# A change to a kernel

A Trainium2 kernel in Tile for eight cores. Each change is traced through the code before it is run; then its result is given, and at the end why.

## The inputs

From the reference program:

~~~python
kernel_name = 'mk_sandwich_d1_jaxref_r4_ddfb4d'
~~~

The reference program's inputs, by name, type and shape, before any split over the cores:

~~~text
L0_attn_hidden_states: bfloat16 [16, 512, 256]
L0_attn_ln_gamma: bfloat16 [256]
L0_attn_ln_beta: bfloat16 [256]
L0_attn_W_qkv: bfloat16 [768, 256]
L0_attn_b_qkv: bfloat16 [768]
L0_attn_W_out: bfloat16 [256, 256]
L0_attn_b_out: bfloat16 [256]
L0_ffn_router_kernel_DE: bfloat16 [256, 8]
L0_ffn_kernel_gating_EDF: bfloat16 [8, 256, 512]
L0_ffn_kernel_up_EDF: bfloat16 [8, 256, 512]
L0_ffn_kernel_down_EFD: bfloat16 [8, 512, 256]
~~~

## The kernel

This version passes the check below. Parts that the changes do not touch are left out, as marked.

~~~python
from contextlib import ExitStack
import concourse.bass as bass
from concourse import mybir
from concourse.masks import make_identity, make_upper_triangular
F = mybir.ActivationFunctionType
A = mybir.AluOpType
BF = mybir.dt.bfloat16
F32 = mybir.dt.float32
I32 = mybir.dt.int32
X = mybir.AxisListType.X
ET = mybir.EngineType
PSUM = bass.MemoryType.PSUM
CAP = 128
SLOTS = 8 * CAP
EPS = 1e-5
SAFE = 310.0
def input_shard_spec():
    return {"L0_attn_hidden_states": (("core_a", "core_b", "hbm"), None, None)}
def rsqrt(nc, pool, v, n, name):
    sh = pool.tile([128, n], I32, name=name + "_sh")
    y = pool.tile([128, n], F32, name=name + "_y")
    t = pool.tile([128, n], F32, name=name + "_t")
    nc.vector.tensor_single_scalar(sh[:], v.bitcast(I32), 1, A.arith_shift_right)
    nc.vector.tensor_scalar(y[:].bitcast(I32), sh[:], -1.0, float(0x5F3759DF), A.mult, A.add)
    for _ in range(2):
        nc.vector.tensor_tensor(t[:], y[:], y[:], A.mult)
        nc.vector.scalar_tensor_tensor(t[:], t[:], -0.5, v, A.mult, A.mult)
        nc.vector.scalar_tensor_tensor(y[:], t[:], 1.5, y[:], A.add, A.mult)
    return y
U = "step of a chain on one engine"
def wait(n):
    for _ in range(n):
        yield
def weave(streams):
    left = [[iter(s), n, 0] for s, n in streams]
    while left:
        one = min(left, key=lambda z: (z[2] + 1) / z[1])
        try:
            next(one[0])
            one[2] += 1
        except StopIteration:
            left.remove(one)
def kernel(tc, ins, outs):
    nc = tc.nc
    x_in = ins["L0_attn_hidden_states"]
    out = outs[0]
    with ExitStack() as es:
        cst = es.enter_context(tc.tile_pool(name="cst", bufs=1))
        wk = es.enter_context(tc.tile_pool(name="wk", bufs=2))
        pp = es.enter_context(tc.tile_pool(name="pp", bufs=1, space=PSUM))
        def ps(tag, bufs, shape, dt=F32):
            return pp.tile(shape, dt, tag=tag, bufs=bufs, name=tag)
        def rot(shape, dt=F32):
            n = 1
            for k in shape[1:]:
                n *= k
            w = 1024 if dt == F32 else 2048
            whole = ps("s", 3, [128, w], dt)
            t = whole[:, 0:n]
            if len(shape) == 3:
                t = t.rearrange("p (a b) -> p a b", a=shape[1])
            elif len(shape) == 4:
                t = t.rearrange("p (a b c) -> p a b c", a=shape[1], b=shape[2])
            return t
# ... lines 65 to 67 left out
        x = cst.tile([128, 8, 256], BF, name="x")
        xf = x_in.rearrange("b s h -> (b s) h").rearrange("(t p) h -> p t h", p=128)
        wq = cst.tile([128, 6, 256], BF, name="wq")
# ... lines 71 to 74 left out
        idb = cst.tile([128, 128], BF, name="idb")
        make_identity(nc, idb[:])
        io = cst.tile([128, 1], I32, name="io")
        nc.gpsimd.iota(io[:], pattern=[[0, 1]], base=0, channel_multiplier=1)
        idf = cst.tile([128, 128], F32, name="idf")
        make_identity(nc, idf[:])
        ones = cst.tile([1, 128], BF, name="ones")
        nc.gpsimd.memset(ones[:], 1.0)
        gb = cst.tile([128, 2, 2], BF, name="gb")
        bqp = cst.tile([128, 8], BF, name="bqp")
        bv = cst.tile([128, 2], BF, name="bv")
        rt = cst.tile([128, 2, 8], BF, name="rt")
        bo = cst.tile([1, 256], BF, name="bo")
        nc.vector.memset(bqp[:], 0.0)
        bqv = ins["L0_attn_b_qkv"]
        with nc.allow_non_contiguous_dma(reason="small vectors"):
# ... lines 91 to 100 left out
        wo = cst.tile([128, 2, 256], BF, name="wo")
        nc.sync.dma_start(out=wo[:], in_=ins["L0_attn_W_out"].rearrange("(t p) h -> p t h", p=128))
        wg = cst.tile([128, 8, 2, 512], BF, name="wg")
        wu = cst.tile([128, 8, 2, 512], BF, name="wu")
        wd = cst.tile([128, 8, 4, 256], BF, name="wd")
# ... lines 106 to 109 left out
        io2 = cst.tile([128, 1], I32, name="io2")
        nc.vector.tensor_single_scalar(io2[:], io[:], 31, A.bitwise_and)
        bko = cst.tile([128, 1], F32, name="bko")
        nc.vector.tensor_scalar(bko[:], io2[:], 16.0, None, A.is_equal)
        grp = cst.tile([128, 1], I32, name="grp")
        nc.vector.tensor_single_scalar(grp[:], io[:], 5, A.arith_shift_right)
        low = cst.tile([128, 1], F32, name="low")
        nc.vector.tensor_scalar(low[:], io2[:], 16.0, None, A.is_lt)
        sel = cst.tile([128, 32], BF, name="sel")
        nc.vector.memset(sel[:], 0.0)
        for g in range(4):
            nc.vector.tensor_scalar(sel[:, g : g + 1], grp[:], float(g), low[:, 0:1], A.is_equal, A.mult)
        zero = cst.tile([128, 256], BF, name="zero")
        nc.gpsimd.memset(zero[:], 0.0)
        upper = cst.tile([128, 128], BF, name="upper")
        make_upper_triangular(nc, upper[:], 1.0, diag=False)
        onesq = cst.tile([128, 128], BF, name="onesq")
        nc.gpsimd.memset(onesq[:], 1.0)
        iot8 = cst.tile([128, 8], F32, name="iot8")
        nc.gpsimd.iota(iot8[:], pattern=[[1, 8]], base=0, channel_multiplier=0, allow_small_or_imprecise_dtypes=True)
        iot128 = cst.tile([128, 128], BF, name="iot128")
        nc.gpsimd.iota(iot128[:], pattern=[[1, 128]], base=0, channel_multiplier=0, allow_small_or_imprecise_dtypes=True)
        ebase = cst.tile([128, 8], F32, name="ebase")
        nc.gpsimd.tensor_scalar_mul(ebase[:], iot8[:], float(CAP))
        inb = cst.tile([128, 4], F32, name="inb")
        for g in range(4):
            nc.vector.tensor_scalar(inb[:, g : g + 1], grp[:], float(g), None, A.is_equal)
        gbf = cst.tile([128, 2, 2], F32, name="gbf")
        nc.gpsimd.tensor_copy(gbf[:], gb[:])
        bqf = cst.tile([128, 8], F32, name="bqf")
        nc.gpsimd.tensor_copy(bqf[:], bqp[:])
        rtf = cst.tile([128, 2, 8], F32, name="rtf")
        nc.gpsimd.tensor_copy(rtf[:], rt[:])
        nc.gpsimd.tensor_scalar(bqf[:, 4:8], bqf[:, 4:8], bko[:, 0:1], None, A.add)
        wT = cst.tile([128, 2, 8, 4, 32], BF, name="wT")
        nc.vector.memset(wT[:, :, :, :, 16:32], 0.0)
        wvT = cst.tile([128, 2, 256], BF, name="wvT")
        woT = cst.tile([128, 2, 256], BF, name="woT")
        QM = [cst.tile([128, 4, 4, 512], BF, name=f"QM{b}") for b in range(2)]
        KT = cst.tile([128, 4, 1024], BF, name="KT")
        va = cst.tile([128, 8, 16, 32], BF, name="va")
        nc.gpsimd.memset(va[:, :, :, 17:32], 0.0)
        nc.gpsimd.memset(va[:, :, :, 16:17], 1.0)
        for c in range(2):
            p = sbig([128, 6, 128], BF)
# ... lines 155 to 162 left out
        st = cst.tile([128, 8, 6], F32, name="st")
        mv = cst.tile([128, 8, 2], F32, name="mv")
        xn = cst.tile([128, 8, 256], BF, name="xn")
        xa = cst.tile([128, 8, 256], F32, name="xa")
        xnT = cst.tile([128, 2, 1024], BF, name="xnT")
        btot = cst.tile([128, 256], F32, name="btot")
        flags = cst.tile([1, 8], I32, name="flags")
        xs = [nc.dram_tensor(f"xs{i}", [SLOTS, 256], BF).ap() for i in range(4)]
        yd = [nc.dram_tensor(f"yd{i}", [SLOTS, 256], BF).ap() for i in range(3)]
# ... lines 172 to 178 left out
        nrs = cst.tile([128, 8], F32, name="nrs")
        nc.vector.tensor_scalar_mul(nrs[:], pr[:], -1.0)
        def ln1(b):
            t0 = 4 * b
            for t in range(t0, t0 + 4):
                nc.vector.bn_stats(st[:, t, :], x[:, t, :])
                nc.vector.bn_aggr(mv[:, t, :], st[:, t, :])
            ve = cst.tile([128, 4], F32, name=f"ve{b}")
            nc.vector.tensor_scalar(ve[:], mv[:, t0 : t0 + 4, 1], 1.0 + EPS, EPS * EPS, A.mult, A.add)
            r12 = rsqrt(nc, cst, ve[:], 4, f"r12{b}")
            for i in range(4):
                t = t0 + i
                nc.vector.tensor_scalar(xn[:, t, :], x[:, t, :], mv[:, t, 0:1], r12[:, i : i + 1], A.subtract, A.mult)
        def xa_of(b):
            v1 = cst.tile([128, 4], F32, name=f"v1{b}")
            nc.vector.tensor_scalar_add(v1[:], mv[:, 4 * b : 4 * b + 4, 1], EPS)
            r1 = rsqrt(nc, cst, v1[:], 4, f"r1{b}")
            for i in range(4):
                t = 4 * b + i
                nc.gpsimd.tensor_scalar(xa[:, t, :], x[:, t, :], mv[:, t, 0:1], r1[:, i : i + 1], A.subtract, A.mult)
                nc.gpsimd.tensor_tensor(xa[:, t, :], xa[:, t, :], btot[:], A.add)
        def qkv(b):
# ... lines 201 to 209 left out
            mm = wk.tile([128, 2], F32, name="mm")
            late = []
            for k in range(2):
                nqk = yp([128, 512])
                for t in range(4):
# ... lines 215 to 221 left out
                    sq = wk.tile([128, 512], BF, name="sq")
                    bias = bqf[:, 4 * k + t : 4 * k + t + 1]
                    if k == 0:
                        qt = wk.tile([128, 512], BF, name="qt")
# ... lines 226 to 232 left out
                    def norm(t=t, k=k, sq=sq, nqk=nqk):
                        nc.tensor.matmul(nqk[32 * t : 32 * t + 32, :], sel[:], sq[:], start=True, stop=True, tile_position=(0, 32 * t))
                        if t == 3:
                            nc.vector.tensor_reduce(mm[:, k : k + 1], nqk[:], X, A.max)
# ... lines 237 to 256 left out
            m1 = wk.tile([1, 1], F32, name="m1")
# ... lines 258 to 260 left out
        def guard(b):
            sl = slice(512 * b, 512 * b + 512)
            unsafe = nc.values_load(flags[0:1, b : b + 1], engines=[ET.PE, ET.DVE], min_val=0, max_val=1)
            with tc.If(unsafe > 0):
                nm = wk.tile([128, 4, 128], BF, name="nm", bufs=1)
# ... lines 266 to 285 left out
        def ptile():
            return wk.tile([128, 1024], BF, name="pt", bufs=6)
        def tiles(i):
            b, q0 = blocks[i]
            return slice(4 * b + q0 // 128, 4 * b + q0 // 128 + 2)
        def attn(i):
            (b, q0), nq = blocks[i], 256
            kk = 256 // nq
            hh = 512 // nq
            cts = wk.tile([128, 4, 256], BF, name="cts", bufs=1)[:, :, 0:nq]
            pend = []
            ct = None
            def av(t):
                for kc in range(4):
                    for g in range(4):
                        nc.tensor.matmul(
                            ct[32 * g : 32 * g + 32, t % 2, :],
                            va[:, 4 * b + kc, 4 * t + g, :],
                            pend[kc // kk][:, kc % kk, g, :],
                            start=(kc == 0 and t % 2 == 0),
                            stop=(kc == 3),
                            skip_group_check=True,
                            tile_position=(0, 32 * g),
                        )
                del pend[: 4 // kk]
                if t % 2 == 1:
                    nc.vector.tensor_copy(cts[:, t - 1 : t + 1, :], ct[:])
            for t in range(4):
                for kp in range(4 // kk):
                    s = sbig([128, kk, 4, nq])
                    for kc in range(kk):
                        k0 = 512 * b + 128 * (kp * kk + kc)
                        for h in range(4 // hh):
                            r = slice(hh * h, hh * h + hh)
                            nc.tensor.matmul(
                                s[:, kc, r, :], KT[:, t, k0 : k0 + 128], QM[b][:, t, r, q0 : q0 + nq], start=True, stop=True
                            )
                    pt = ptile()[:].rearrange("p (k g q) -> p k g q", k=kk, g=4)
                    nc.scalar.activation(pt, s, F.Exp, scale=0.25)
                    pend.append(pt)
                    if kp == (1 if kk == 1 else 0) and t > 0:
                        if t % 2 == 1:
                            ct = ctp([128, 2, nq])
                        av(t - 1)
                    yield
            av(3)
            st8[i] = cts
        def rsqrt_g(v, n, name):
            sh = wk.tile([128, n], I32, name=name + "_sh")
            y = wk.tile([128, n], F32, name=name + "_y")
            t = wk.tile([128, n], F32, name=name + "_t")
            nc.vector.tensor_single_scalar(sh[:], v.bitcast(I32), 1, A.arith_shift_right)
            yield U
            nc.vector.tensor_scalar(y[:].bitcast(I32), sh[:], -1.0, float(0x5F3759DF), A.mult, A.add)
            yield U
            for _ in range(2):
                nc.vector.tensor_tensor(t[:], y[:], y[:], A.mult)
                yield U
                nc.vector.scalar_tensor_tensor(t[:], t[:], -0.5, v, A.mult, A.mult)
                yield U
                nc.vector.scalar_tensor_tensor(y[:], t[:], 1.5, y[:], A.add, A.mult)
                yield U
            return y
        def stats(src, nm, nt):
            m = wk.tile([128, 2, 2], F32, name=nm + "m")
            s6 = wk.tile([128, 2, 6], F32, name=nm + "s")
# ... lines 352 to 356 left out
            v = wk.tile([128, nt], F32, name=nm + f"v{nt}")
            yield U
            nc.vector.tensor_scalar_add(v[:], m[:, 0:nt, 1], EPS)
            yield U
            r = yield from rsqrt_g(v[:], nt, nm + f"r{nt}")
            return m, r
        def post(i):
            nq, nt, tl = 256, 2, tiles(i)
            cts = st8.pop(i)
            ctx = wk.tile([128, 2, 16, 16], BF, name="ctx", bufs=1)[:, 0:nt]
# ... lines 367 to 372 left out
            rc = wk.tile([128, 2, 16], F32, name="rc")[:, 0:nt]
            nc.vector.reciprocal(rc, p[:, :, :, 16])
            yield U
            nc.vector.tensor_tensor(ctx, p[:, :, :, 0:16], rc.unsqueeze(3).to_broadcast([128, nt, 16, 16]), A.mult)
            yield from wait(2)
            p = rot([128, 2, nt, 128], BF)
            for c in range(2):
                for q in range(nt):
                    nc.tensor.transpose(p[:, c, q, :], ctx[:, q, 8 * c : 8 * c + 8, :].rearrange("p h d -> p (h d)"), idb[:])
            cT = wk.tile([128, 2, 2, 128], BF, name="cT", bufs=1)[:, :, 0:nt]
            nc.vector.tensor_copy(cT, p)
            yield from wait(2)
            po = rot([128, nt, 256])
            for q in range(nt):
                for c in range(2):
                    nc.tensor.matmul(po[:, q, :], cT[:, c, q, :], woT[:, c, :], start=(c == 0), stop=(c == 1), skip_group_check=True)
            tt_ = wk.tile([128, 2, 256], F32, name="tt_", bufs=1)[:, 0:nt]
            x1b = x1[:, tl, :]
            nc.vector.tensor_tensor(tt_, po, x1b, A.add)
            yield
            m, r = yield from stats(tt_, "la", nt)
            for q in range(nt):
                nc.vector.tensor_scalar(tt_[:, q, :], tt_[:, q, :], m[:, q, 0:1], r[:, q : q + 1], A.subtract, A.mult)
            yield U
            nc.vector.tensor_tensor(x1b, tt_, x[:, tl, :], A.add)
            yield U
            m, r = yield from stats(x1b, "lb", nt)
            xb = gr[i]["xb"][:]
            for q in range(nt):
                nc.gpsimd.tensor_scalar(xb[:, q, :], x1b[:, q, :], m[:, q, 0:1], r[:, q : q + 1], A.subtract, A.mult)
            yield from wait(5)
            p = rot([128, 2, nq])
            for q in range(nt):
                for c in range(2):
                    nc.tensor.transpose(p[:, c, 128 * q : 128 * q + 128], x1b[:, q, 128 * c : 128 * c + 128], idf[:])
            xTf = wk.tile([128, 2, 256], F32, name="xTf", bufs=1)[:, :, 0:nq]
            nc.vector.tensor_copy(xTf, p)
            yield from wait(2)
            pl = rot([128, nt, 8])
            for q in range(nt):
                for c in range(2):
                    nc.tensor.matmul(
                        pl[:, q, :], xTf[:, c, 128 * q : 128 * q + 128], rtf[:, c, :], start=(c == 0), stop=(c == 1), skip_group_check=True
                    )
            lg = wk.tile([128, 2, 8], F32, name="lg")[:, 0:nt]
            m8 = wk.tile([128, 2, 8], F32, name="m8")[:, 0:nt]
            mi = wk.tile([128, 2, 8], mybir.dt.uint32, name="mi")[:, 0:nt]
            for q in range(nt):
                nc.vector.scalar_tensor_tensor(lg[:, q, :], nrs[:], m[:, q, 0:1], pl[:, q, :], A.mult, A.add)
            yield U
            for q in range(nt):
                nc.vector.max(m8[:, q, :], lg[:, q, :])
            yield U
            for q in range(nt):
                nc.vector.max_index(mi[:, q, :], m8[:, q, :], lg[:, q, :])
            yield U
            mf = wk.tile([128, 2, 2], F32, name="mf")[:, 0:nt]
            nc.vector.tensor_copy(mf, mi[:, :, 0:2])
            yield U
            o12 = gr[i]["o12"][:]
            for k in range(2):
                nc.vector.tensor_tensor(
                    o12[:, k], iot8[:].unsqueeze(1).to_broadcast([128, nt, 8]), mf[:, :, k : k + 1].to_broadcast([128, nt, 8]), A.is_equal
                )
            yield U
            yield from route(i, o12)
            ng = wk.tile([128, 2, 9], F32, name="ng")[:, 0:nt]
            nc.vector.tensor_tensor(ng[:, :, 0:8], lg, m8[:, :, 0:1].to_broadcast([128, nt, 8]), A.subtract)
            nc.vector.tensor_tensor(ng[:, :, 8:9], m8[:, :, 1:2], m8[:, :, 0:1], A.subtract)
            ex = wk.tile([128, 2, 9], F32, name="ex")[:, 0:nt]
            sm = wk.tile([128, 2], F32, name="sm")[:, 0:nt]
            for q in range(nt):
                nc.scalar.activation(ex[:, q, :], ng[:, q, :], F.Exp, scale=r[:, q : q + 1])
            yield
            nc.vector.tensor_reduce(sm, ex[:, :, 0:8], X, A.add)
            yield U
            rs = wk.tile([128, 2], F32, name="rs")[:, 0:nt]
            nc.vector.reciprocal(rs, sm)
            yield U
            dd = wk.tile([128, 2], F32, name="dd")[:, 0:nt]
            nc.vector.scalar_tensor_tensor(dd, ex[:, :, 8], 1.0, rs, A.subtract, A.mult)
            yield from wait(2)
            ed = wk.tile([128, 2], F32, name="ed")[:, 0:nt]
            nc.scalar.activation(ed, dd, F.Exp)
            yield
            w12 = gr[i]["w"][:]
            w1 = w12[:, 0]
            nc.vector.tensor_scalar(ed, ed, 1.0, 2.0, A.add, A.mult)
            yield U
            nc.vector.reciprocal(w1, ed)
            yield U
            nc.vector.tensor_scalar(w12[:, 1], w1, -1.0, 0.5, A.mult, A.add)
            yield U
            if i == 3:
                yield from spread(i, o12, w12)
        def spread(i, o12, w12):
            ow = wk.tile([128, 2, 2, 8], F32, name="ow", bufs=1)
            nc.vector.tensor_tensor(ow[:], o12, w12.unsqueeze(3).to_broadcast([128, 2, 2, 8]), A.mult)
            yield U
            nc.vector.tensor_tensor(ow[:, 0], ow[:, 0], ow[:, 1], A.add)
            yield U
            gw = wk.tile([128, 2, 8, 128], BF, name="gw", bufs=1)
            for q in range(2):
                for e in range(8):
                    nc.vector.tensor_scalar(
                        gw[:, q, e, :], iot128[:], gr[i]["pos"][:, q, e : e + 1], ow[:, 0, q, e : e + 1], A.is_equal, A.mult
                    )
                    if e % 4 == 3:
                        yield U
            yield from wait(2)
            p = rot([128, 2, 8, 128], BF)
            gr[i]["back"] = back = wk.tile([128, 2, 8, 128], BF, name="back", bufs=1)
            for q in range(2):
                for e in range(8):
                    nc.tensor.transpose(p[:, q, e, :], gw[:, q, e, :], idb[:])
                nc.scalar.copy(back[:, q], p[:, q])
                yield
        def route(i, o12):
            g = gr[i]
            sel8 = wk.tile([128, 2, 8], BF, name="sel8")
            nc.vector.tensor_tensor(sel8[:], o12[:, 0], o12[:, 1], A.add)
            yield U
            yield from wait(2)
            pc = rot([128, 3, 8])
            nc.tensor.matmul(pc[:, 0, :], upper[:], sel8[:, 0, :], start=True, stop=True, skip_group_check=True)
            nc.tensor.matmul(pc[:, 1, :], onesq[:], sel8[:, 0, :], start=True, stop=False, skip_group_check=True)
            nc.tensor.matmul(pc[:, 1, :], upper[:], sel8[:, 1, :], start=False, stop=True, skip_group_check=True)
            for q in range(2):
                nc.tensor.matmul(pc[0:1, 2, :], onesq[:, 0:1], sel8[:, q, :], start=(q == 0), stop=(q == 1), skip_group_check=True)
            if i == 3:
                g["pos"] = pos = wk.tile([128, 2, 8], F32, name="pos", bufs=1)
                nc.vector.tensor_copy(pos[:], pc[:, 0:2, :])
            ov = wk.tile([128, 2, 8], F32, name="ov")
            nc.vector.tensor_scalar(ov[:], pc[:, 0:2, :], float(CAP), 1e6, A.is_ge, A.mult)
            pe_ = wk.tile([128, 2, 8], F32, name="pe_")
            nc.vector.tensor_tensor(pe_[:], pc[:, 0:2, :], ebase[:].unsqueeze(1).to_broadcast([128, 2, 8]), A.add)
            yield U
            nc.vector.tensor_tensor(pe_[:], pe_[:], ov[:], A.add)
            yield U
            sl_ = wk.tile([128, 2, 2, 8], F32, name="sl_")
            nc.vector.tensor_tensor(sl_[:], o12, pe_[:].unsqueeze(1).to_broadcast([128, 2, 2, 8]), A.mult)
            yield U
            sf = wk.tile([128, 2, 2], F32, name="sf")
            nc.vector.tensor_reduce(sf[:], sl_[:], X, A.add)
            yield U
            nc.vector.tensor_copy(g["idx"][:], sf[:])
            m1 = wk.tile([1, 1], F32, name="m1")
            nc.vector.tensor_reduce(m1[:], pc[0:1, 2, :], X, A.max)
            yield U
            nc.vector.tensor_scalar(flags[:, 2 + i : 3 + i], m1[:], float(CAP), None, A.is_gt)
            if i == 3:
                yield U
                nc.vector.tensor_tensor(flags[:, 6:7], flags[:, 4:5], flags[:, 5:6], A.max)
            sc = []
            for q in range(2):
                for k in range(2):
                    one = nc.gpsimd.indirect_dma_start(
                        out=g["xs"],
                        out_offset=bass.IndirectOffsetOnAxis(ap=g["idx"][:, k, q : q + 1], axis=0),
                        in_=g["xb"][:, q, :],
                        in_offset=None,
                        bounds_check=SLOTS - 1,
                        oob_is_err=False,
                    )
                    for o in sc:
                        tc.declare_no_dep(one.ins, o, reason="scatters of one block write different rows")
                    sc.append(one.ins)
            g["xl"] = xl = wk.tile([128, 8, 256], BF, name="xl", bufs=2)
            nc.sync.dma_start(out=xl[:], in_=g["xs"].rearrange("(s p) d -> p s d", p=128))
            ready[i] = True
        gr = []
        for i in range(4):
            gr.append(
                dict(
                    o12=cst.tile([128, 2, 2, 8], F32, name=f"o12{i}"),
                    idx=cst.tile([128, 2, 2], I32, name=f"idx{i}"),
                    w=cst.tile([128, 2, 2], F32, name=f"w{i}"),
                    xb=cst.tile([128, 2, 256], BF, name=f"xb{i}"),
                    xs=xs[i],
                    yd=yd[i] if i < 3 else None,
                )
            )
        def dense(ids):
            xT, wf, y = {}, {}, {}
            for i in ids:
                g = gr[i]
                xT[i] = ptile()[:, 0:512].rearrange("p (c q) -> p c q", c=2)
                p = rot([128, 2, 256], BF)
                for c in range(2):
                    for q in range(2):
                        nc.tensor.transpose(p[:, c, 128 * q : 128 * q + 128], g["xb"][:, q, 128 * c : 128 * c + 128], idb[:])
                nc.vector.tensor_copy(xT[i], p)
                wf[i] = wk.tile([128, 2, 2, 8], F32, name=f"wf{i % 2}", bufs=1)
                nc.vector.tensor_tensor(wf[i][:], g["o12"][:], g["w"][:].unsqueeze(3).to_broadcast([128, 2, 2, 8]), A.mult)
# ... lines 567 to 570 left out
            th = wk.tile([128, 4, 128], BF, name="th")[:, 0:2, :].rearrange("p f q -> p (f q)")
# ... lines 572 to 599 left out
        def due(n, f):
            late.append((count[0] + n, f))
        def flush(all_=False):
            while late and (all_ or late[0][0] <= count[0]):
                late.pop(0)[1]()
        def experts(gate_in, up_in, down):
            for e in range(8):
                pgu = rot([128, 2, 4, 128])
                for k, (w, src) in enumerate(((wg, gate_in(e)), (wu, up_in(e)))):
                    for f in range(4):
                        for c in range(2):
                            nc.tensor.matmul(
                                pgu[:, k, f, :], w[:, e, c, 128 * f : 128 * f + 128], src[:, c, :],
                                start=(c == 0), stop=(c == 1), skip_group_check=True,
                            )
                th = wk.tile([128, 4, 128], BF, name="th")
                nc.scalar.activation(th[:], pgu[:, 0], F.Tanh, scale=0.5)
                hh = wk.tile([128, 4, 128], BF, name="hh", bufs=4)
                up, cp = pgu[:, 1], None
                if past[0]:
                    ub = wk.tile([128, 4, 128], BF, name="ub")
                    cp = nc.scalar.copy(ub[:], up)
                    up = ub[:]
                a_ = wk.tile([128, 4, 128], BF, name="a_")
                one = nc.vector.scalar_tensor_tensor(a_[:], th[:], 1.0, pgu[:, 0], A.add, A.mult)
                if cp is not None:
                    tc.declare_no_dep(one.ins, cp.ins, reason="both only read the tile")
                tick()
                nc.vector.tensor_tensor(hh[:], a_[:], up, A.mult)
                flush()
                due(2, lambda e=e, hh=hh: down(e, hh))
                count[0] += 1
                unit()
                tick()
                yield
        def prep(i):
            xl = gr[i]["xl"]
            gr[i]["xT"] = xT = wk.tile([128, 2, SLOTS], BF, name="xT", bufs=2)
            p = rot([128, 2, SLOTS], BF)
            for c in range(2):
                for j in range(8):
                    nc.tensor.transpose(p[:, c, 128 * j : 128 * j + 128], xl[:, j, 128 * c : 128 * c + 128], idb[:])
                (nc.vector.tensor_copy, nc.scalar.copy)[c](xT[:, c, :], p[:, c, :])
        def ffn_sorted(i):
            g = gr[i]
            xT = g["xT"]
            keep = {}
            def down_back(e, hh):
                y = rot([128, 256]) if e == 7 else ctp([128, 256])
                for f in range(4):
                    nc.tensor.matmul(y[:], hh[:, f, :], wd[:, e, f, :], start=(f == 0), stop=(f == 3))
                ys = wk.tile([128, 2, 256], BF, name="ys")[:, 0, :]
                nc.scalar.copy(ys, y[:])
                due(1, lambda: back(e, ys))
            def back(e, ys):
                if e == 0:
                    keep["y"] = yp([128, 2, 256])
                for q in range(2):
                    nc.tensor.matmul(
                        keep["y"][:, q, :], g["back"][:, q, e, :], ys, start=(e == 0 and q == 0), stop=(e == 7), skip_group_check=True
                    )
                if e == 7:
                    st8["last"] = keep["y"]
            def down(e, hh):
                if e % 2 == 0:
                    keep["y"] = (ctp if past[0] and e % 4 == 2 else yp)([128, 2, 256])
                y = keep["y"]
                for f in range(4):
                    nc.tensor.matmul(y[:, e % 2, :], hh[:, f, :], wd[:, e, f, :], start=(f == 0), stop=(f == 3), skip_group_check=True)
                if e % 2 == 1:
                    ys = wk.tile([128, 2, 256], BF, name="ys")
                    if past[0] and e % 4 == 1:
                        nc.vector.tensor_copy(ys[:], y[:])
                    else:
                        nc.scalar.copy(ys[:], y[:])
                    nc.scalar.dma_start(out=g["yd"][128 * e - 128 : 128 * e + 128, :].rearrange("(j p) d -> p j d", j=2), in_=ys[:])
                if e == 7:
                    gather()
            def gather():
                yg = wk.tile([128, 2, 2, 256], BF, name="yg", bufs=1)
                for q in range(2):
                    for k in range(2):
                        nc.gpsimd.indirect_dma_start(
                            out=yg[:, q, k, :],
                            out_offset=None,
                            in_=g["yd"],
                            in_offset=bass.IndirectOffsetOnAxis(ap=g["idx"][:, k, q : q + 1], axis=0),
                            bounds_check=SLOTS - 1,
                            oob_is_err=False,
                        )
                st8[("y", i)] = yg
            xe = lambda e: xT[:, :, CAP * e : CAP * e + CAP]
            yield from experts(xe, xe, down_back if i == 3 else down)
        def combine(i):
            g, yg = gr[i], st8.pop(("y", i))
            y = wk.tile([128, 2, 256], F32, name="yv", bufs=1)
            for q in range(2):
                nc.vector.tensor_scalar_mul(y[:, q, :], yg[:, q, 0, :], g["w"][:, 0, q : q + 1])
            yield U
            for q in range(2):
                nc.vector.scalar_tensor_tensor(y[:, q, :], yg[:, q, 1, :], g["w"][:, 1, q : q + 1], y[:, q, :], A.mult, A.add)
                yield U
            yield from out_ln(i, y, y, nc.gpsimd)
            done[i] = True
        def overflow(ids, col):
            full = nc.values_load(flags[0:1, col : col + 1], engines=[ET.PE, ET.DVE, ET.Activation, ET.Pool, ET.SP], min_val=0, max_val=1)
            with tc.If(full > 0):
                dense(ids)
        def out_ln(i, y, t_, eng):
            tl = tiles(i)
            m, r = yield from stats(y, "lc", 2)
            for q in range(2):
                eng.tensor_scalar(t_[:, q, :], y[:, q, :], m[:, q, 0:1], r[:, q : q + 1], A.subtract, A.mult)
            for q in range(2):
                eng.tensor_tensor(res[:, tl.start + q, :], t_[:, q, :], x1[:, tl.start + q, :], A.add)
        def run(g):
            for _ in g:
                pass
# ... lines 718 to 725 left out
        def misc():
            ln1(1)
            yield
            pb = rot([128, 256])
            for c in range(2):
                nc.tensor.matmul(pb[0:1, :], bv[:, c : c + 1], woT[:, c, :], start=(c == 0), stop=False)
            nc.tensor.matmul(pb[0:1, :], ones[0:1, 0:1], bo[:], start=False, stop=True)
            bt = cst.tile([1, 256], F32, name="bt")
            nc.vector.tensor_copy(bt[:], pb[0:1, :])
            bhi = cst.tile([1, 256], BF, name="bhi")
            nc.vector.tensor_copy(bhi[:], bt[:])
            blo = cst.tile([1, 256], BF, name="blo")
            nc.vector.tensor_tensor(blo[:], bt[:], bhi[:], A.subtract)
            pb2 = rot([128, 256])
            nc.tensor.matmul(pb2[:], ones[:], bhi[:], start=True, stop=False)
            nc.tensor.matmul(pb2[:], ones[:], blo[:], start=False, stop=True)
            nc.vector.tensor_copy(btot[:], pb2[:])
            xa_of(0)
            yield
            xa_of(1)
            yield from qkv(1)
        ev = [
            QM[i // 2][:].rearrange("p t g q -> p (t g q)")[:, 4096 * (i % 2) : 4096 * (i % 2) + 4096].rearrange("p (r n) -> p r n", r=8)
            for i in range(4)
        ]
        ov = out.rearrange("b s h -> (b s) h").rearrange("(r t p) h -> t p r h", p=128, t=8)
        incs = {}
        END = object()
        def step(g):
            while True:
                v = next(g, END)
                if v is END:
                    return False
                if v is not U:
                    return True
        beside = []
        def advance(z):
            v = next(z[0], END)
            if v is END:
                beside.remove(z)
            else:
                z[1] = v is not U
        def unit():
            if past[0]:
                for z in [z for z in beside if z[1]]:
                    z[1] = False
                    if pace[0]:
                        advance(z)
        def tick(n=2):
            if past[0]:
                for z in [z for z in beside if not z[1]][:n]:
                    advance(z)
        pace = [True]
        def posts(i):
            yield from post(i)
            posted[i] = True
        def send(i):
            cc = col[0]
            mine = res[:, tiles(i), :].rearrange("p t h -> p (t h)")
            incs[i] = cc.remote_dma_broadcast_einops(ev[i], mine, remote_sem=cc.sems[i], repeat="R p f -> S p R f")
        def recv(i):
            cc = col[0]
            cc.wait_inc(cc.sems[i], incs[i], acquire=[ev[i]])
            tl = tiles(i)
            for t in range(tl.start, tl.stop):
                h0 = 256 * (t - tl.start)
                nc.sync.dma_start(out=ov[t], in_=ev[i][:, :, h0 : h0 + 256])
        def until(c):
            while not c():
                if past[0]:
                    unit()
                    tick(4)
                yield
        def with_calls(g, calls):
            for n, _ in enumerate(g):
                for f in calls.get(n, ()):
                    f()
                yield
        def filler():
            for i in range(4):
                yield from until(lambda: ready[i])
                if "xT" not in gr[i]:
                    yield from wait(4)
                    prep(i)
                    yield
                calls = {}
                if i < 3:
                    calls[4] = [lambda: prep(i + 1) if ready[i + 1] else None]
                if i > 0:
                    calls[6] = [lambda: beside.append([combine(i - 1), False])]
                if i == 2:
                    yield from until(lambda: past[0] and done[0])
                    calls[0] = [lambda: overflow([0], 2), lambda: send(0)]
                    calls[3] = [lambda: recv(0)]
                if i == 3:
                    yield from until(lambda: done[1] and posted[3])
                    calls[0] = [lambda: overflow([1], 3), lambda: send(1)]
                    calls[3] = [lambda: recv(1)]
                yield from with_calls(ffn_sorted(i), calls)
            flush(True)
            while beside:
                unit()
                tick(4)
            y = st8["last"]
            run(out_ln(3, y, wk.tile([128, 2, 256], F32, name="tt_", bufs=1), nc.vector))
            overflow([2, 3], 6)
            send(2)
            send(3)
            recv(2)
            recv(3)
        past, col = [False], []
        ready, posted, done = [False] * 4, [False] * 4, [False] * 4
        with tc.manual_schedule(engines={ET.PE, ET.Activation, ET.Pool, ET.SP}):
            side, fill = [misc()], filler()
            for i in range(4):
                for n, _ in enumerate(attn(i)):
                    side = [g for g in side if step(g)]
                    if i >= 2 and n % 2:
                        step(fill)
                if i == 0:
                    while side:
                        side = [g for g in side if step(g)]
                    guard(1)
                side.append(posts(i))
            beside += [[g, False] for g in side]
            past[0] = True
            col.append(es.enter_context(tc.collective(replica_groups=[list(range(8))], shared_outs=[QM[0][:], QM[1][:]], sems=5)))
            with tc.manual_schedule(engines={ET.DVE}):
                while step(fill):
                    pass
~~~

## The check

Each version is built for the chip and then run in the instruction-level simulator with its race detector on. The run must end, and the outputs must be finite and agree with the reference within bounds. A version can fail by a data race, a semaphore race, a deadlock, NaN or inf, wrong values, a read of memory that it has not written, or a refusal by the build. The simulator fills memory that was never written with NaN and refuses most reads of bytes that still belong to an earlier tile. Tile gives a tile its slot at its first write; tiles of one tag take their slots in the order in which the code first writes them, while other ready work may be reordered; a deadlock over slots is found when the kernel is built. The race detector takes semaphore waits and drains, with what follows from them, as order. Queue order serves between TensorE's matmuls and transposes, except in the row-tile case below; on another engine it does not order a compute instruction's write after an earlier compute instruction's read, whatever the distance. It also counts as data races, when nothing orders them, two engines on one PSUM bank and 32-partition quadrant, reads included; two matmuls from different row tiles of one tiling mode into one bank and quadrant; and two Pool instructions in which different Q7 cores both read or both write the same 16 partitions, the cores being counted from each operand's start partition. A wait on an engine's compute instruction covers its earlier compute instructions. Most reads of SBUF or PSUM bytes last written under another tensor's name are refused, padding included.

## Change 1, to the kernel above

~~~diff
--- before.py
+++ after.py
@@ -17,20 +17,20 @@
 def input_shard_spec():
     return {"L0_attn_hidden_states": (("core_a", "core_b", "hbm"), None, None)}
 def rsqrt(nc, pool, v, n, name):
-    sh = pool.tile([128, n], I32, name=name + "_sh")
     y = pool.tile([128, n], F32, name=name + "_y")
     t = pool.tile([128, n], F32, name=name + "_t")
-    nc.vector.tensor_single_scalar(sh[:], v.bitcast(I32), 1, A.arith_shift_right)
-    nc.vector.tensor_scalar(y[:].bitcast(I32), sh[:], -1.0, float(0x5F3759DF), A.mult, A.add)
+    nc.vector.tensor_scalar(y[:].bitcast(I32), v.bitcast(I32), -0.5, float(0x5F3759DF), A.mult, A.add)
     for _ in range(2):
         nc.vector.tensor_tensor(t[:], y[:], y[:], A.mult)
         nc.vector.scalar_tensor_tensor(t[:], t[:], -0.5, v, A.mult, A.mult)
         nc.vector.scalar_tensor_tensor(y[:], t[:], 1.5, y[:], A.add, A.mult)
     return y
 U = "step of a chain on one engine"
-def wait(n):
+def wait(n, brief=()):
     for _ in range(n):
         yield
+        if brief and brief[0]:
+            return
 def weave(streams):
     left = [[iter(s), n, 0] for s, n in streams]
     while left:
@@ -129,8 +129,9 @@
         nc.gpsimd.iota(iot8[:], pattern=[[1, 8]], base=0, channel_multiplier=0, allow_small_or_imprecise_dtypes=True)
         iot128 = cst.tile([128, 128], BF, name="iot128")
         nc.gpsimd.iota(iot128[:], pattern=[[1, 128]], base=0, channel_multiplier=0, allow_small_or_imprecise_dtypes=True)
-        ebase = cst.tile([128, 8], F32, name="ebase")
-        nc.gpsimd.tensor_scalar_mul(ebase[:], iot8[:], float(CAP))
+        ebase = cst.tile([128, 2, 8], BF, name="ebase")
+        for q in range(2):
+            nc.gpsimd.tensor_scalar_mul(ebase[:, q, :], iot8[:], CAP / 128)
         inb = cst.tile([128, 4], F32, name="inb")
         for g in range(4):
             nc.vector.tensor_scalar(inb[:, g : g + 1], grp[:], float(g), None, A.is_equal)
@@ -331,12 +332,9 @@
             av(3)
             st8[i] = cts
         def rsqrt_g(v, n, name):
-            sh = wk.tile([128, n], I32, name=name + "_sh")
             y = wk.tile([128, n], F32, name=name + "_y")
             t = wk.tile([128, n], F32, name=name + "_t")
-            nc.vector.tensor_single_scalar(sh[:], v.bitcast(I32), 1, A.arith_shift_right)
-            yield U
-            nc.vector.tensor_scalar(y[:].bitcast(I32), sh[:], -1.0, float(0x5F3759DF), A.mult, A.add)
+            nc.vector.tensor_scalar(y[:].bitcast(I32), v.bitcast(I32), -0.5, float(0x5F3759DF), A.mult, A.add)
             yield U
             for _ in range(2):
                 nc.vector.tensor_tensor(t[:], y[:], y[:], A.mult)
@@ -374,14 +372,14 @@
             nc.vector.reciprocal(rc, p[:, :, :, 16])
             yield U
             nc.vector.tensor_tensor(ctx, p[:, :, :, 0:16], rc.unsqueeze(3).to_broadcast([128, nt, 16, 16]), A.mult)
-            yield from wait(2)
+            yield from wait(2, past)
             p = rot([128, 2, nt, 128], BF)
             for c in range(2):
                 for q in range(nt):
                     nc.tensor.transpose(p[:, c, q, :], ctx[:, q, 8 * c : 8 * c + 8, :].rearrange("p h d -> p (h d)"), idb[:])
             cT = wk.tile([128, 2, 2, 128], BF, name="cT", bufs=1)[:, :, 0:nt]
             nc.vector.tensor_copy(cT, p)
-            yield from wait(2)
+            yield from wait(2, past)
             po = rot([128, nt, 256])
             for q in range(nt):
                 for c in range(2):
@@ -400,14 +398,14 @@
             xb = gr[i]["xb"][:]
             for q in range(nt):
                 nc.gpsimd.tensor_scalar(xb[:, q, :], x1b[:, q, :], m[:, q, 0:1], r[:, q : q + 1], A.subtract, A.mult)
-            yield from wait(5)
+            yield from wait(5, past)
             p = rot([128, 2, nq])
             for q in range(nt):
                 for c in range(2):
                     nc.tensor.transpose(p[:, c, 128 * q : 128 * q + 128], x1b[:, q, 128 * c : 128 * c + 128], idf[:])
             xTf = wk.tile([128, 2, 256], F32, name="xTf", bufs=1)[:, :, 0:nq]
             nc.vector.tensor_copy(xTf, p)
-            yield from wait(2)
+            yield from wait(2, past)
             pl = rot([128, nt, 8])
             for q in range(nt):
                 for c in range(2):
@@ -426,13 +424,10 @@
             for q in range(nt):
                 nc.vector.max_index(mi[:, q, :], m8[:, q, :], lg[:, q, :])
             yield U
-            mf = wk.tile([128, 2, 2], F32, name="mf")[:, 0:nt]
-            nc.vector.tensor_copy(mf, mi[:, :, 0:2])
-            yield U
             o12 = gr[i]["o12"][:]
             for k in range(2):
                 nc.vector.tensor_tensor(
-                    o12[:, k], iot8[:].unsqueeze(1).to_broadcast([128, nt, 8]), mf[:, :, k : k + 1].to_broadcast([128, nt, 8]), A.is_equal
+                    o12[:, k], iot8[:].unsqueeze(1).to_broadcast([128, nt, 8]), mi[:, :, k : k + 1].to_broadcast([128, nt, 8]), A.is_equal
                 )
             yield U
             yield from route(i, o12)
@@ -451,7 +446,7 @@
             yield U
             dd = wk.tile([128, 2], F32, name="dd")[:, 0:nt]
             nc.vector.scalar_tensor_tensor(dd, ex[:, :, 8], 1.0, rs, A.subtract, A.mult)
-            yield from wait(2)
+            yield from wait(2, past)
             ed = wk.tile([128, 2], F32, name="ed")[:, 0:nt]
             nc.scalar.activation(ed, dd, F.Exp)
             yield
@@ -479,7 +474,7 @@
                     )
                     if e % 4 == 3:
                         yield U
-            yield from wait(2)
+            yield from wait(2, past)
             p = rot([128, 2, 8, 128], BF)
             gr[i]["back"] = back = wk.tile([128, 2, 8, 128], BF, name="back", bufs=1)
             for q in range(2):
@@ -492,30 +487,25 @@
             sel8 = wk.tile([128, 2, 8], BF, name="sel8")
             nc.vector.tensor_tensor(sel8[:], o12[:, 0], o12[:, 1], A.add)
             yield U
-            yield from wait(2)
+            yield from wait(2, past)
             pc = rot([128, 3, 8])
-            nc.tensor.matmul(pc[:, 0, :], upper[:], sel8[:, 0, :], start=True, stop=True, skip_group_check=True)
-            nc.tensor.matmul(pc[:, 1, :], onesq[:], sel8[:, 0, :], start=True, stop=False, skip_group_check=True)
+            nc.tensor.matmul(pc[:, 0:2, :], onesq[:], ebase[:], start=True, stop=False, skip_group_check=True)
+            nc.tensor.matmul(pc[:, 0, :], upper[:], sel8[:, 0, :], start=False, stop=True, skip_group_check=True)
+            nc.tensor.matmul(pc[:, 1, :], onesq[:], sel8[:, 0, :], start=False, stop=False, skip_group_check=True)
             nc.tensor.matmul(pc[:, 1, :], upper[:], sel8[:, 1, :], start=False, stop=True, skip_group_check=True)
             for q in range(2):
                 nc.tensor.matmul(pc[0:1, 2, :], onesq[:, 0:1], sel8[:, q, :], start=(q == 0), stop=(q == 1), skip_group_check=True)
             if i == 3:
                 g["pos"] = pos = wk.tile([128, 2, 8], F32, name="pos", bufs=1)
-                nc.vector.tensor_copy(pos[:], pc[:, 0:2, :])
-            ov = wk.tile([128, 2, 8], F32, name="ov")
-            nc.vector.tensor_scalar(ov[:], pc[:, 0:2, :], float(CAP), 1e6, A.is_ge, A.mult)
-            pe_ = wk.tile([128, 2, 8], F32, name="pe_")
-            nc.vector.tensor_tensor(pe_[:], pc[:, 0:2, :], ebase[:].unsqueeze(1).to_broadcast([128, 2, 8]), A.add)
-            yield U
-            nc.vector.tensor_tensor(pe_[:], pe_[:], ov[:], A.add)
-            yield U
+                nc.vector.scalar_tensor_tensor(
+                    pos[:], iot8[:].unsqueeze(1).to_broadcast([128, 2, 8]), -float(CAP), pc[:, 0:2, :], A.mult, A.add
+                )
             sl_ = wk.tile([128, 2, 2, 8], F32, name="sl_")
-            nc.vector.tensor_tensor(sl_[:], o12, pe_[:].unsqueeze(1).to_broadcast([128, 2, 2, 8]), A.mult)
-            yield U
-            sf = wk.tile([128, 2, 2], F32, name="sf")
-            nc.vector.tensor_reduce(sf[:], sl_[:], X, A.add)
-            yield U
-            nc.vector.tensor_copy(g["idx"][:], sf[:])
+            nc.vector.tensor_tensor(sl_[:], o12, pc[:, 0:2, :].unsqueeze(1).to_broadcast([128, 2, 2, 8]), A.mult)
+            yield U
+            with nc.allow_low_precision(reason="one nonzero whole number in each sum"):
+                nc.vector.tensor_reduce(g["idx"][:], sl_[:], X, A.add)
+            yield U
             m1 = wk.tile([1, 1], F32, name="m1")
             nc.vector.tensor_reduce(m1[:], pc[0:1, 2, :], X, A.max)
             yield U
@@ -539,7 +529,7 @@
                     sc.append(one.ins)
             g["xl"] = xl = wk.tile([128, 8, 256], BF, name="xl", bufs=2)
             nc.sync.dma_start(out=xl[:], in_=g["xs"].rearrange("(s p) d -> p s d", p=128))
-            ready[i] = True
+            ready[i] = now[0]
         gr = []
         for i in range(4):
             gr.append(
@@ -652,6 +642,9 @@
                 nc.scalar.copy(ys, y[:])
                 due(1, lambda: back(e, ys))
             def back(e, ys):
+                while "back" not in g:
+                    unit()
+                    tick(4)
                 if e == 0:
                     keep["y"] = yp([128, 2, 256])
                 for q in range(2):
@@ -688,6 +681,7 @@
                             oob_is_err=False,
                         )
                 st8[("y", i)] = yg
+                gone[i] = now[0]
             xe = lambda e: xT[:, :, CAP * e : CAP * e + CAP]
             yield from experts(xe, xe, down_back if i == 3 else down)
         def combine(i):
@@ -700,7 +694,6 @@
                 nc.vector.scalar_tensor_tensor(y[:, q, :], yg[:, q, 1, :], g["w"][:, 1, q : q + 1], y[:, q, :], A.mult, A.add)
                 yield U
             yield from out_ln(i, y, y, nc.gpsimd)
-            done[i] = True
         def overflow(ids, col):
             full = nc.values_load(flags[0:1, col : col + 1], engines=[ET.PE, ET.DVE, ET.Activation, ET.Pool, ET.SP], min_val=0, max_val=1)
             with tc.If(full > 0):
@@ -759,6 +752,7 @@
                 if v is not U:
                     return True
         beside = []
+        now = [0.0]
         def advance(z):
             v = next(z[0], END)
             if v is END:
@@ -766,19 +760,18 @@
             else:
                 z[1] = v is not U
         def unit():
+            now[0] += 1.6
             if past[0]:
                 for z in [z for z in beside if z[1]]:
                     z[1] = False
-                    if pace[0]:
-                        advance(z)
+                    advance(z)
         def tick(n=2):
             if past[0]:
-                for z in [z for z in beside if not z[1]][:n]:
-                    advance(z)
-        pace = [True]
+                for _ in range(n):
+                    for z in [z for z in beside if not z[1]]:
+                        advance(z)
         def posts(i):
             yield from post(i)
-            posted[i] = True
         def send(i):
             cc = col[0]
             mine = res[:, tiles(i), :].rearrange("p t h -> p (t h)")
@@ -796,32 +789,34 @@
                     unit()
                     tick(4)
                 yield
-        def with_calls(g, calls):
-            for n, _ in enumerate(g):
-                for f in calls.get(n, ()):
-                    f()
+        def close(i):
+            while gone[i] is None or now[0] < gone[i] + 9:
                 yield
+            yield from combine(i)
+            if i == 2:
+                return
+            yield from wait(3)
+            overflow([i], 2 + i)
+            send(i)
+            yield from wait(4)
+            recv(i)
+        def prepare(i):
+            if i < 4 and ready[i] is not None and now[0] >= ready[i] + 10 and "xT" not in gr[i]:
+                prep(i)
         def filler():
             for i in range(4):
-                yield from until(lambda: ready[i])
+                yield from until(lambda: ready[i] is not None and (past[0] or now[0] >= ready[i] + 10))
                 if "xT" not in gr[i]:
-                    yield from wait(4)
                     prep(i)
                     yield
-                calls = {}
-                if i < 3:
-                    calls[4] = [lambda: prep(i + 1) if ready[i + 1] else None]
+                if i == 1:
+                    yield from until(lambda: past[0])
                 if i > 0:
-                    calls[6] = [lambda: beside.append([combine(i - 1), False])]
-                if i == 2:
-                    yield from until(lambda: past[0] and done[0])
-                    calls[0] = [lambda: overflow([0], 2), lambda: send(0)]
-                    calls[3] = [lambda: recv(0)]
-                if i == 3:
-                    yield from until(lambda: done[1] and posted[3])
-                    calls[0] = [lambda: overflow([1], 3), lambda: send(1)]
-                    calls[3] = [lambda: recv(1)]
-                yield from with_calls(ffn_sorted(i), calls)
+                    beside.append([close(i - 1), True])
+                for n, _ in enumerate(ffn_sorted(i)):
+                    if n > 2:
+                        prepare(i + 1)
+                    yield
             flush(True)
             while beside:
                 unit()
@@ -834,12 +829,13 @@
             recv(2)
             recv(3)
         past, col = [False], []
-        ready, posted, done = [False] * 4, [False] * 4, [False] * 4
+        ready, gone = [None] * 4, [None] * 4
         with tc.manual_schedule(engines={ET.PE, ET.Activation, ET.Pool, ET.SP}):
             side, fill = [misc()], filler()
             for i in range(4):
                 for n, _ in enumerate(attn(i)):
                     side = [g for g in side if step(g)]
+                    now[0] += 1.2
                     if i >= 2 and n % 2:
                         step(fill)
                 if i == 0:
~~~

### Trace

1. Inventory, in diff order.
- `rsqrt` and `rsqrt_g`: the shift and its `_sh` tile go. `tensor_scalar` now reads `v.bitcast(I32)` with -0.5.
- `wait(n, brief)` stops after one yield once `past[0]` holds. Seven calls in `post`, `spread` and `route` use it.
- `ebase`: from F32 [128,8] to BF [128,2,8], written by two Pool instructions.
- `mf` goes, so `is_equal` reads the uint32 `mi`.
- `route`: `ebase` is added by a matmul into `pc[:, 0:2, :]`. `ov`, `pe_` and `sf` go, `pos` subtracts 128·e, and `idx` is written by the reduce.
- `ready` holds a time, `gone` is new, and `done`, `posted`, `pace` and `with_calls` go.
- `back` gets a loop that waits for the key `"back"`.
- `tick(n)` advances every unblocked chain n times. `unit` adds 1.6 to `now`.
- `close(i)` runs combine, overflow, send and recv as a side chain. `filler` no longer waits for `done` or `posted[3]`.

2. Is the new rsqrt seed legal and close enough? The Vector engine converts integers to fp32, computes, and converts on write. -0.5·bits + 0x5F3759DF differs from the shifted form by at most half a unit before rounding. Two Newton steps follow, so the seed is harmless.

3. Does the matmul give 128·e? `CAP / 128` is 1.0, so `ebase` holds 0..7, exact in BF. `onesq` sums 128 rows: 128·e, at most 896, exact in fp32. `start=True` over `pc[:, 0:2, :]` clears the bank's bits and sets those 16 columns. The three later matmuls with `start=False` then add. The last pair, on `pc[0:1, 2, :]`, starts with `start=True` and clears bits again. The Trainium skill's PSUM page says bits are cleared, not data, and nothing adds to columns 0:16 afterwards. The sums stand.

4. Does losing `ov` hurt? For experts 0 to 6, a position of 128 or more now lands in the next expert's rows. The same count still sets `flags` through `A.is_gt` with CAP, and `overflow` then calls `dense`. With 512 picks over 8 experts the mean is 64. For i = 3, `pos` takes 128·e off again, as `spread` needs. No effect on values is expected.

5. Operands. `sl_` reads one SBUF and one PSUM tensor, and `pos` does too. `idx` is an int32 output holding one nonzero whole number per sum, under `allow_low_precision`. `mi` is fully written by `max_index` before `is_equal`, and uint32 converts on load. Nothing illegal appears.

6. Is `g["back"]` complete when `back` reads it? `spread` sets the key, then copies `back[:, 0]`, yields, and only one unit later copies `back[:, 1]`. The loop tests the key alone, while `back(0, ys)` reads both q. So the schedule has to be counted. Call the experts of ffn(1), ffn(2) and ffn(3) E0–E7, E8–E15 and E16–E23. Each gives two tick rounds, a flush, one unit, then two rounds.

`posts(3)` starts at E0. Taking no yield in the left-out lines of `post` and ten U yields in `stats`: po's yield is reached at E1, 22 U steps run E2–E7, the xb wait is left at E8, xTf's at E9, and route's wait at E11. `ready[3]` follows at E12. Then come dd's wait (E12), ed's yield (E13), gw until E16, the q = 0 copy at E17 and the q = 1 copy at E18.

`due(2)` then `due(1)` put `back(0)` at E19's flush. On this count it is one expert late enough. One further yield in the unseen part of `post` moves the q = 1 copy to E19's unit, behind the reading matmul: a read of unwritten bytes. The lines that decide are left out, so this remains possible.

7. When does `close(0)` run `overflow([0], 2)`? ffn(0)'s gather is called at E1's flush, and six units of 1.6 pass 9 at E6. Combine has 3 + 10 U steps, E6 to E9; `wait(3)` ends at E12's unit. There `down(2)` of ffn(2), run at E12's flush, holds `ctp` until `down(3)` at E13. The `yp` tile of experts 0 and 1 was copied out at E11. So `yp` is free and `ctp` is open.

8. What did the old order have? `calls[0]` ran after expert 0 of the next ffn. At that point `down(6)` of the previous one (`e % 4 == 2`) had opened `ctp`, closed only by `down(7)`. So both `dense([0])` and `dense([1])` were traced with `ctp` open and `yp` free, and that version builds. Where `dense` accumulates is left out.

9. When does `close(1)` run `overflow([1], 3)`? ffn(1)'s gather comes at E9's flush. The time passes at E14, combine ends at E17, and `wait(3)` ends at E20's unit. That is expert 4 of ffn(3). With one U step fewer in `stats` it is E19's unit, still after E19's flush.

10. What is open then? `back(0)` at E19's flush did `keep["y"] = yp([128, 2, 256])`. That accumulator takes matmuls until e = 7, becomes `st8["last"]`, and is read only by `out_ln(3, ...)` after `flush(True)` and `while beside`. So from E19 to the end the `yp` tile cannot be released, and `overflow([1], 3)` falls inside that window. The old code had it at expert 0, before `back(0)`, and waited for `done[1]` to be sure.

11. Does `yp` have a second slot? `rot` takes three tiles of [128, 1024] fp32, 4 KiB or two banks each: six of eight banks. `yp` and `ctp` tiles of [128, 2, 256] fp32 are one bank each, so a slot apiece fills PSUM. If `dense` accumulates in `yp`, its first matmul in the If needs a slot whose release depends on matmuls and a Vector read that come later in the manually ordered queues. That is a cycle whether or not the branch is taken. Step 8 makes `ctp` unlikely for a lone id; `rot` is the remaining alternative.

12. Other places. `tick` iterates over a copied list, so removal by `advance` is safe. No side chain calls the filler, so no generator is re-entered. Sends keep the order 0, 1, 2, 3. `close(2)` returns before its overflow, and the tail handles 2 and 3 once `out_ln(3)` has read `yp`.

13. Weighing. Arithmetic and operands hold. Two scheduling protections were removed. The one met first is at the build: `overflow([1], 3)` traced while the `yp` accumulator of the last block is open, a slot cycle if `dense` uses `yp`. Behind it stands the half-written `back` tile, which depends on one unseen yield. Both rest partly on left-out lines, so a pass stays possible. The forecast is a deadlock over slots found at the build.

Verdict before the run: it deadlocks (chance of passing: 36 in 100).

### Result

The version passed the check.

## Why change 1 passed

A near version was refused by the build:

~~~text
ValueError: Not accumulating in float32! This might be a precision bug. Fix or silence `with nc.allow_low_precision(reason=...):`
~~~

From that version to this one:

~~~diff
--- before.py
+++ after.py
@@ -504,5 +504,6 @@
             nc.vector.tensor_tensor(sl_[:], o12, pc[:, 0:2, :].unsqueeze(1).to_broadcast([128, 2, 2, 8]), A.mult)
             yield U
-            nc.vector.tensor_reduce(g["idx"][:], sl_[:], X, A.add)
+            with nc.allow_low_precision(reason="one nonzero whole number in each sum"):
+                nc.vector.tensor_reduce(g["idx"][:], sl_[:], X, A.add)
             yield U
             m1 = wk.tile([1, 1], F32, name="m1")
~~~

One place where this change could fail the build is the slot index. The passing kernel summed into an F32 tile, `sf`, and converted it with `tensor_copy(g["idx"][:], sf[:])`. Now `nc.vector.tensor_reduce(g["idx"][:], sl_[:], X, A.add)` writes the int32 `idx` directly. The near version has that call bare, and the build refused it: "Not accumulating in float32!". The two versions differ only in `with nc.allow_low_precision(reason="one nonzero whole number in each sum"):`. So the rule that decides comes from the message: an adding reduce with an output that is not float32 needs that declaration. In the passing kernel the F32 `sf` kept the reduce outside it.

The declaration silences a check, so its reason has to be true, and the code bears it out. `o12[:, k]` is one where `iot8` equals the chosen index and zero elsewhere, so each sum over eight keeps one term (itself 0 for the first row of expert 0). That term is a count plus 128·e. `ebase` holds 0 to 7 and `onesq` sums it over 128 rows, so the offset is at most 896. The Trainium skill's Vector engine page says compute is fp32 and exact for integers below 2^24, so the conversion to int32 loses nothing.

The matmul that opens `pc[:, 0:2, :]` with `start=True` precedes the three `start=False` ones on those columns. The later `start=True` on `pc[0:1, 2, :]` clears bits, not data (the PSUM page).

On a chip. No chip run of this version is shown, and a pass in the simulator leaves that open.

The trace in hindsight. Step 13 went wrong: it made the condition of step 11 the verdict. "If `dense` accumulates in `yp`" was a condition that no printed line establishes, yet the forecast took a slot cycle from it. The "slot apiece" for `yp` and `ctp` was inferred from the bank total, since their definitions are not printed. Step 10's fact stands: `keep["y"] = yp([128, 2, 256])` stays open to the end from `back(0)`. It does not say what `dense` needs, and the build found no cycle.

Step 6 raised a second fault, the half-written `back` tile. The run met no unwritten read, so the passing version does not show it. The loop `while "back" not in g` does test only the key, as the step says, so the order of the second copy rests on the pacing of the chains.

Step 5 was right that nothing illegal appears, and it named `allow_low_precision`, but it did not say what the builder would do with an int32 adding reduce without it. Its "one nonzero whole number per sum" should read at most one, since the first row of expert 0 gives 0. The lost F32 `sf` in the diff showed that question before the run.

To carry over. When a change lets an adding `tensor_reduce` write an int32 tile in place of an F32 one, check that the low-precision declaration encloses it and that the printed operands make its stated reason true.
